# A change to a kernel

A Trainium2 kernel in raw Bass. Each change is traced through the code before it is run; then its result is given, and at the end why.

## The kernel

This version passes the check below. Parts that the changes do not touch are left out, as marked.

~~~python
from contextlib import ExitStack
import concourse.bass as bass
from concourse import mybir
F32 = mybir.dt.float32
F32R = mybir.dt.float32r
BF16 = mybir.dt.bfloat16
I32 = mybir.dt.int32
U32 = mybir.dt.uint32
ALU = mybir.AluOpType
ACT = mybir.ActivationFunctionType
AX = mybir.AxisListType
P = 128
LN_EPS = 1e-5
PARTS3 = ((0, 0), (0, 1), (1, 0))
def at_least(eng, sem, value):
# ... lines 16 to 31 stand in the diff
    def step(self, ins):
        ins.then_inc(self.sem, 1)
        self.n += 1
        self.eng.wait_ge(self.sem, self.base + self.n)
def norm_length(twice):
    return 15 + (twice > 0)
# ... lines 38 to 52 left out
        ins = dve.scalar_tensor_tensor(out=v[:, 0:twice], in0=a[:, 0:twice], scalar=LN_EPS, in1=v[:, 0:twice], op0=ALU.mult, op1=ALU.add)
# ... lines 54 to 64 left out
def norm_steps(dve, s, stats, mean, rstd, tmp, twice):
    for n in range(norm_length(twice)):
        s.step(norm_step(dve, n, stats, mean, rstd, tmp, twice))
def program(nc, A, out):
    NB, S, D = A["x"].shape
    assert S == P and D == 256
    KD = D // P
    ctx = ExitStack()
    def sb(name, shape, dt=F32, where=ctx, side="left"):
        return where.enter_context(nc.sbuf_tensor(name, shape, dt, side=side))
    def ps(name, shape, dt=F32, where=ctx):
        return where.enter_context(nc.psum_tensor(name, shape, dt))
    def sem(name, where=ctx):
        return where.enter_context(nc.semaphore(name))
    with ctx:
        x_sb = sb("x_sb", [P, NB, D])
        m1 = sorted_tokens(nc, A, NB, D)
        rows = sb("rows", [P, NB, m1["ROW"]])
        ctx_sb = rows[:, :, 0:D]
        ident = sb("ident", [P, P])
        gates = sb("gates", [P, 4])
        mean, rstd, stats = sb("mean", [P, 2 * NB]), sb("rstd", [P, 2 * NB]), sb("stats", [P, 2 * NB, 6])
        nt2 = [sb(f"norm_tmp{i}", [P, 2 * NB]) for i in range(3)]
        (x_mean, c_mean), (x_rstd, c_rstd) = ((t[:, 0:NB], t[:, NB:2 * NB]) for t in (mean, rstd))
        x_stats, c_stats = stats[:, 0:NB, :], stats[:, NB:2 * NB, :]
        nt = [t[:, 0:NB] for t in nt2]
# ... lines 91 to 97 stand in the diff
                      s1=sb("m0_s1", [P, NE + 1, KF], F32, early), s2=sb("m0_s2", [P, NE + 1, D], F32, early),
                      gamma=sb("m0_gamma", [P, KD], F32, early), beta=sb("m0_beta", [P, KD], F32, early),
                      router=sb("m0_router", [P, KD, NE], F32, early), zeros=sb("m0_zeros", [P, D], F32, early),
# ... lines 101 to 116 stand in the diff
    NH = 16
    HD = D // NH
    NG = 4
    NQK, NV = 3, 4
    NE, F = A["L0_ffn_expert_w1"].shape[:2]
    KF = F // P
    NHALF, NRAW = 2 * (NE + 1), 3
    w1t, w2t, s1, s2, ones, zeros, xg = (m0[n] for n in ("w1t", "w2t", "s1", "s2", "ones", "zeros", "xg"))
# ... lines 125 to 145 left out
        raw = [sb(f"t_raw{i}", [P, KF * D], F32, c) for i in range(NRAW)]
# ... lines 147 to 157 left out
        psX = ps("a0_psX", [P, 4, P], F32, c)
# ... lines 159 to 257 left out
                def step(t):
                    if due(t + 1):
                        below(t + 1)
                    if there(t + 3):
                        residual(t + 3)
# ... lines 263 to 309 left out
                def keep(h):
                    e, w, _ = half(h)
                    act.wait_ge(s["turned"], h + 1)
                    dst = w1t[:, e, :, :].rearrange("p k f -> p (k f)") if w == 0 else w2t[:, e, :, :].rearrange("p k f -> p (k f)")
                    act.activation(dst, psQ[:].rearrange("p a m t -> p (a m t)").bitcast(BF16), ACT.Copy).then_inc(s["kept"], 1)
# ... lines 315 to 385 left out
                def split(i):
                    dve.wait_ge(s["max_done"], 2 * i + 2)
                    if i == 0:
                        dve.wait_ge(s["zeroed"], 1)
                    at_least(dve, s["nmt_done"], i)
                    dve.tensor_copy(nmw[:, :, 0:NG], nmax[:]).then_inc(s["nm_hi"], 1)
                    dve.wait_ge(s["nm_hi"], i + 1)
                    dve.tensor_tensor(nmw[:, :, NG:2 * NG], nmax[:], nmw[:, :, 0:NG].bitcast(F32), ALU.subtract).then_inc(s["nm_done"], 1)
# ... lines 394 to 404 left out
                def statistics(i):
                    dve.wait_ge(s["x_done"], i + 1)
                    dve.bn_stats(x_stats[:, i, :], x_sb[:, i, :])
# ... lines 408 to 590 left out
def prefix_steps(dve, s, src, bufs, n):
    a, b = src, bufs[0]
    shift, turn = 1, 0
    while shift < n:
# ... lines 595 to 597 left out
        a, b = b, bufs[turn % 2]
# ... lines 599 to 605 stand in the diff
    NT = NB + NE
    SH = NE
    w1t, w2t, s1, s2, gamma, beta, router, ones, upper, xg = (
        m0[n] for n in ("w1t", "w2t", "s1", "s2", "gamma", "beta", "router", "ones", "upper", "xg"))
    yg = nc.dram_tensor("m0_expert_out", (NT * P, D), F32, kind="Internal").ap()
    n_sb = sb("m0_n", [P, NB, D], F32, over, "right")
    prob = sb("m0_prob", [P, NB], F32, over, "right")
    pos = sb("m0_pos", [P, NB], U32, over, "right")
    with ExitStack() as c:
# ... lines 615 to 632 stand in the diff
    with ExitStack() as c:
# ... lines 634 to 638 left out
        with nc.Block() as block:
            @block.vector
            def _(dve):
                k = Steps(dve, s["steps"])
# ... lines 643 to 650 left out
                def split(i, b):
                    dve.wait_ge(s["scaled"], i + 1)
                    k = Steps(dve, s["steps"], base + i)
                    k.step(dve.tensor_copy(hT[0][:, :, i, :], h[b][:]))
                    dve.tensor_tensor(hT[1][:, :, i, :], h[b][:], hT[0][:, :, i, :].bitcast(F32), ALU.subtract)\
                       .then_inc(s["split"], 1)
# ... lines 657 to 676 left out
            def _(pool):
                with pool.Fori(0, NB // 2) as i:
                    for b in range(2):
                        pool.wait_ge(s["normed"], i * 2 + b + 1)
                        pool.tensor_copy(n_sb[:, i * 2 + b, 0:D], n_t[b][:]).then_inc(s["kept"], 1)
# ... lines 682 to 710 left out
            def _(act):
                def scale(i, b, first=False):
# ... lines 713 to 722 left out
                    ins.then_inc(s["scaled"], 1)
                scale(0, 0, True)
                scale(1, 1, True)
                with act.Fori(1, NB // 2) as i:
                    for b in range(2):
                        scale(i * 2 + b, b)
def route_top1(nc, sb, ps, sem, NB, NE, NT, D, logits, prob, pos, owner, ones, upper, gates):
    with ExitStack() as c:
        best = sb("r0_best", [P, NB, 8], F32, c)
        index = sb("r0_index", [P, NB, 8], U32, c)
        shifted = sb("r0_shifted", [P, NB, NE], F32, c)
# ... lines 734 to 745 left out
        after = sb("r0_after", [P, NT, NE], F32, c)
# ... lines 747 to 749 left out
        s = {n: sem(f"r0_{n}", c) for n in "steps iota_done shifted_done exp_done hot_done ranked".split()}
        with nc.Block() as block:
# ... lines 752 to 757 stand in the diff
                act.activation(expd[:], shifted[:], ACT.Exp).then_inc(s["exp_done"], 1)
            @block.tensor
            def _(pe):
                pe.wait_ge(s["hot_done"], 1)
                flat = hot[:].rearrange("p b e -> p (b e)")
                pe.matmul(psR[:, 0, :], upper[:], flat, start=True, stop=True)
                pe.matmul(psR[:, 1, :], ones[:], flat, start=True, stop=True).then_inc(s["ranked"], 1)
            @block.vector
            def _(dve):
                k = Steps(dve, s["steps"])
# ... lines 768 to 798 left out
                k.step(dve.tensor_copy(pos[:], posf[:]))
                k.step(dve.tensor_tensor(after[:], iota[:].unsqueeze(2).to_broadcast([P, NT, NE]),
# ... lines 801 to 807 stand in the diff
        g = [sb(f"s0_g{i}", [P, KF, 2 * P], F32, c) for i in range(2)]
# ... lines 809 to 815 stand in the diff
                for i in range(NB):
                    pool.indirect_dma_start(xg, bass.IndirectOffsetOnAxis(ap=pos[:, i:i + 1], axis=0), n_sb[:, i, :], None)\
                        .then_inc(scattered, 16)
# ... lines 819 to 850 left out
            def _(act):
                def silu(i, b):
                    for q in range(NQ):
                        act.wait_ge(s["up"], i * NQ + q + 1)
                        at_least(act, s["g_lo"], (i - 2) * NQ + q + 1)
                        for j in range(2):
# ... lines 857 to 877 stand in the diff
                    at_least(dve, s["down"], (i - 1) * 2)
                    for q in range(NQ):
                        own = slice(2 * q, 2 * q + 2)
                        dve.wait_ge(s["silu"], i * NQ + q + 1)
                        dve.tensor_copy(gs[b][0][:, own, :], g[b][:, own, :]).then_inc(s["g_hi"], 1)
# ... lines 883 to 895 stand in the diff
        xin = [sb(f"e0_xin{i}", [P, D], F32, c) for i in range(NIN)]
        h = [sb(f"e0_h{i}", [P, KD, P], F32, c) for i in range(2)]
        hs = [[sb(f"e0_h{n}{i}", [P, KD, P], F32R, c) for n in ("hi", "lo")] for i in range(2)]
        u = [sb(f"e0_u{i}", [P, F], F32, c) for i in range(2)]
# ... lines 900 to 911 stand in the diff
        def steps(step):
# ... lines 913 to 916 left out
        with nc.Block() as block:
            @block.sync
            def _(sp):
# ... lines 920 to 928 left out
                def step(t):
                    if there(t - LAG_OUT):
                        store(t - LAG_OUT)
                    if there(t + NIN - 1):
                        load(t + NIN - 1)
# ... lines 934 to 939 stand in the diff
# ... lines 940 to 946 left out
                def up(j):
                    b = j % 2
                    e = pe.value_load(owner[0:1, j:j + 1], min_val=0, max_val=SH - 1)
                    pe.wait_ge(s["split"], j + 1)
                    at_least(pe, s["up_out"], j - 1)
                    for n, (a, part) in enumerate([(a, part) for a in range(KD) for part in range(2)]):
                        ins = pe.matmul(psH[b][:], hs[b][part][:, a, :], w1t[:, e, a, :], start=(n == 0), stop=(n == 2 * KD - 1))
                    ins.then_inc(s["up"], 1)
# ... lines 955 to 980 left out
            def _(act):
# ... lines 982 to 1002 left out
                def step(t):
                    if there(t):
                        scale(t)
                    if there(t - LAG_UP):
                        up_out(t - LAG_UP)
                    if there(t - LAG_TURN2):
                        silu(t - LAG_TURN2)
# ... lines 1010 to 1016 stand in the diff
                    at_least(dve, s["up"], j - 1)
                    k = Steps(dve, s["steps"], j)
                    k.step(dve.tensor_copy(hs[b][0][:], h[b][:]))
                    dve.tensor_tensor(hs[b][1][:], h[b][:], hs[b][0][:].bitcast(F32), ALU.subtract).then_inc(s["split"], 1)
# ... lines 1021 to 1024 left out
                    k = Steps(dve, s["steps2"], j)
                    k.step(dve.tensor_copy(gs[b][0][:], g[b][:]))
                    dve.tensor_tensor(gs[b][1][:], g[b][:], gs[b][0][:].bitcast(F32), ALU.subtract).then_inc(s["split2"], 1)
# ... lines 1028 to 1032 left out
                    dve.tensor_tensor(y[b][:], psY[b][:], s2[:, e, :], ALU.mult).then_inc(s["y_done"], 1)
                def step(t):
                    if there(t - LAG_OUT):
                        out(t - LAG_OUT)
                    if there(t - 1):
                        split(t - 1)
                    if there(t - LAG_TURN2 - 1):
                        split2(t - LAG_TURN2 - 1)
# ... lines 1041 to 1055 stand in the diff
    PAIRS = NB // 2
    scale = float(DH) ** -0.5
    with ExitStack() as c:
        wq, wk = ([w[:, n, :].rearrange("p (k n) -> p k n", k=KD) for n in range(2)] for w in (m["w1"], m["w2"]))
        nw = [sb(f"a1_nw{n}", [P, KD, NH, D], F32R, c) for n in ("hi", "lo")]
# ... lines 1061 to 1088 stand in the diff
                                         (bv[:], A["L1_xattn_bkv"][NI:2 * NI].rearrange("(h p) -> p h", p=P)),
# ... lines 1090 to 1094 left out
                            sp.dma_start(dst, src).then_inc(s["small_in"], 16)
                    sp.wait_ge(s["small_in"], 128)
                @block.tensor
# ... lines 1098 to 1118 stand in the diff
                        ins = pe.matmul(psB[:], bvw[:, h, :], rawo[:, h, :], start=(h == 0), stop=(h == NH - 1))
                    ins.then_inc(s["b_done"], 1)
# ... lines 1121 to 1185 stand in the diff
        kv = [sb(f"a1_kv{i}", [P, 2, D], F32, c) for i in range(2)]
        tok = [[sb(f"a1_tok{n}{i}", [P, 2, 2, D], F32R, c) for n in ("hi", "lo")] for i in range(2)]
        kvT = [[sb(f"a1_kvT{n}{i}", [P, KD, 2, 2, P], F32R, c) for n in ("hi", "lo")] for i in range(2)]
        q = [[sb(f"a1_q{n}{i}", [P, 2, P], F32R, c) for n in ("hi", "lo")] for i in range(2)]
        k_ = [[sb(f"a1_k{n}{i}", [P, 2, 2 * P], F32R, c) for n in ("hi", "lo")] for i in range(2)]
        probs = [sb(f"a1_probs{i}", [P, 2, 2 * P], F32, c) for i in range(2)]
        pT = [[sb(f"a1_pT{n}{i}", [P, 2, 2, 2, P], F32R, c) for n in ("hi", "lo")] for i in range(2)]
        u = [[sb(f"a1_u{n}{i}", [P, KD, 2 * P], F32R, c) for n in ("hi", "lo")] for i in range(2)]
# ... lines 1194 to 1198 left out
        psU = [ps(f"a1_psU{i}", [P, KD, 2 * P], F32, c) for i in range(2)]
# ... lines 1200 to 1206 stand in the diff
        UNITS = NU + LAG_Y
# ... lines 1208 to 1212 left out
            return 2 + sum(coming(m, TURN_AT) is not None for m in range(min(n, NU)))
# ... lines 1214 to 1221 stand in the diff
                                     (m["proj"][:], A["proj_T"].rearrange("(k p) e -> p k e", p=P)),
# ... lines 1223 to 1227 left out
                for e in range(NE):
# ... lines 1229 to 1233 left out
                    sp.dma_start(rows[:, 0:D].rearrange("(t p) d -> p t d", p=P), zeros[:].unsqueeze(1).to_broadcast([P, TP, D]))\
# ... lines 1235 to 1240 stand in the diff
            def _(pe):
# ... lines 1242 to 1327 left out
            def _(act):
# ... lines 1329 to 1357 left out
                def weigh(ch):
                    act.wait_ge(s["u_done"], ch + 1)
                    at_least(act, s["y_done"], ch - 1)
                    act.activation(u[ch % 2][0][:], psU[ch % 2][:], ACT.Copy).then_inc(s["u_hi"], 1)
# ... lines 1362 to 1368 stand in the diff
                for n in range(UNITS):
# ... lines 1370 to 1382 left out
                    if 0 <= n - NU - 1 < 2:
# ... lines 1384 to 1389 stand in the diff
                                   pattern=[[1, P]], channel_multiplier=-1).then_inc(s["m1_const"], 1)
# ... lines 1391 to 1403 left out
            def _(dve):
                def norm(b):
# ... lines 1406 to 1411 stand in the diff
                    ins.then_inc(s["centred"], 1)
# ... lines 1413 to 1455 left out
                def statistics(pair):
                    dve.wait_ge(s["x_done"], pair + 1)
                    for b in (2 * pair, 2 * pair + 1):
                        ins = dve.bn_stats(x_stats[:, b, :], x_sb[:, b, :])
                    ins.then_inc(s["stats_done"], 1)
# ... lines 1461 to 1467 stand in the diff
                    if n == 0:
                        dve.wait_ge(s["stats_done"], PAIRS - 1)
# ... lines 1470 to 1479 left out
                for n in range(UNITS):
# ... lines 1481 to 1495 left out
                        turn(n - LAG_T)
# ... lines 1497 to 1502 stand in the diff
                    if n in (NU, NU + 1, NU + 2):
# ... lines 1504 to 1509 left out
def sorted_tokens(nc, A, NB, D):
    NE = A["fc1_T"].shape[0]
    NTOK, ROW = NB * P, D + 16
    CAP = -(-(-(-NTOK * 2 // NE) * 5) // 4)
    NSLOT = NE * CAP
    return dict(NE=NE, CAP=CAP, ROW=ROW, xg=nc.dram_tensor("m1_sorted", (NSLOT + 2 * NTOK, ROW), F32, kind="Internal").ap(),
                yg=nc.dram_tensor("m1_results", (2 * NTOK + NSLOT, D), F32, kind="Internal").ap())
def feed_forward_1(nc, A, sb, ps, sem, NB, D, KD, x_sb, ident, gates, x_stats, x_mean, x_rstd, nt, m1, m, out):
    NE, CAP, ROW, xg, yg = (m1[n] for n in ("NE", "CAP", "ROW", "xg", "yg"))
    F, KS = A["fc1_T"].shape[2], A["sh1_T"].shape[1] // P
    NTOK, NSLOT = NB * P, NE * CAP
    PAIRS, NQ, KF, NT, HALF = NB // 2, KS // 2, F // P, CAP // P, CAP // 2
    NC, NG, NY, NI = 2 * KF, 4, 4, 4
    assert CAP % P == 0 and HALF <= 512 and KD * F == KF * D and NQ == NG
    rows_sb, b2s, ones, upper, b1, proj, pb, eb = (m[n] for n in ("rows", "b2s", "ones", "upper", "b1", "proj", "pb", "eb"))
    with ExitStack() as c:
        turned = sb("m1_turned", [P, 2 * KD * NB * P], F32R, c)
        hT = [turned[:, n * KD * NB * P:(n + 1) * KD * NB * P].rearrange("p (k b t) -> p k b t", k=KD, b=NB) for n in range(2)]
        w1 = [m["w1"][:, n, :].rearrange("p (k f) -> p k f", k=KD) for n in range(2)]
        w2 = [m["w2"][:, n, :].rearrange("p (k d) -> p k d", k=KS) for n in range(2)]
# ... lines 1530 to 1552 left out
        results = sb("f1_results", [P, NB, D], F32, c)
        index = [sb(f"f1_index{i}", [P, NT], U32, c) for i in range(NI)]
        psH = [ps(f"f1_psH{i}", [P, 4 * P], F32, c) for i in range(NQ)]
        psY = [ps(f"f1_psY{i}", [P, 2, D], F32, c) for i in range(2)]
        psX = [ps(f"f1_psX{i}", [P, 4 * P], F32, c) for i in range(2)]
# ... lines 1558 to 1560 left out
        marks, tot, pre0, pre1, rank, hots, own = (sb(f"r1_{n}", [P, 2, NB, NE], F32, c)
                                                   for n in "marks tot pre0 pre1 rank hots own".split())
        kept, least = sb("r1_kept", [P, NB, NE], F32, c), sb("r1_least", [P, NB, NE], F32, c)
        ws, wk = sb("r1_ws", [P, 2, NB], F32, c), sb("r1_wk", [P, 2, NB], F32, c)
# ... lines 1565 to 1569 left out
        at, has, lost = (sb(f"r1_{n}", [P, 2, NB], F32, c) for n in "at has lost".split())
# ... lines 1571 to 1579 left out
        bits_of = lambda r: bits[:, r, :].unsqueeze(2).to_broadcast([P, CANDS, NE])
# ... lines 1581 to 1588 stand in the diff
                 "indexed x_biased combined out_done").split()
        s = {n: sem(f"f1_{n}", c) for n in names}
        w1_in, w2_in, x_in = ([sem(f"f1_{n}_in{i}", c) for i in range(2)] for n in ("w1", "w2", "x"))
        y_out = [sem(f"f1_y_out{i}", c) for i in range(NY)]
        scattered = [[sem(f"f1_scattered{n}{h}", c) for h in range(2)] for n in range(2)]
        GROUPS = 4
        gathered = [[sem(f"f1_gathered{n}{j}", c) for j in range(GROUPS)] for n in range(2)]
        PG = NB // GROUPS
        xg_t = xg[0:NSLOT].rearrange("(e t p) d -> e p t d", p=P, t=NT)
        yg_b = yg[0:2 * NTOK].rearrange("(n b p) d -> n p b d", p=P, n=2)
        flat = lambda t: t[:].rearrange("p a n -> p (a n)")
# ... lines 1600 to 1615 left out
        with nc.Block() as block:
# ... lines 1617 to 1669 left out
            def _(pe):
# ... lines 1671 to 1678 stand in the diff
                        t = 2 * q + j
# ... lines 1680 to 1714 left out
                turn_row(1)
# ... lines 1716 to 1727 stand in the diff
                            up(i + 1, q)
# ... lines 1729 to 1906 left out
                k = Steps(dve, s["steps"])
                def split(i, q):
                    dve.wait_ge(s["g_hi"], i * NQ + q + 1)
                    dve.tensor_tensor(gs[i % 2][1][:, 2 * q:2 * q + 2, :], g[q % 2], gs[i % 2][0][:, 2 * q:2 * q + 2, :].bitcast(F32),
                                      ALU.subtract).then_inc(s["g_lo"], 1)
                def keep(i, j):
                    n = 2 * i + j
                    dve.wait_ge(s["down"], n + 1)
                    dve.scalar_tensor_tensor(out=x_sb[:, n, :], in0=psY[j][:, 0, :], scalar=gates[:, 3:4], in1=x_sb[:, n, :],
                                             op0=ALU.mult, op1=ALU.add).then_inc(s["kept"], 1)
# ... lines 1917 to 1920 left out
                    dve.tensor_tensor(hT[1][:, :, i, :], psN(i), hT[0][:, :, i, :].bitcast(F32), ALU.subtract).then_inc(s["h_lo"], 1)
# ... lines 1922 to 2049 left out
                    dve.tensor_tensor(y[n % NY][:], psY[n % 2][:, 0, :], xb2[:, e, :], ALU.add).then_inc(s["y_done"], 1)
# ... lines 2051 to 2113 left out
    A = {k[3:]: nc.dram_tensor(k, v.shape, mybir.dt.from_np(v.dtype), kind="ExternalInput").ap() for k, v in arrays.items()}
# ... lines 2115 to 2117 left out
~~~

## The check

Each version is built for the chip and then run in the instruction-level simulator with its race detector on. The run must end, and the outputs must be finite and agree with the reference within bounds. A version can fail by a data race, a semaphore race, a deadlock, NaN or inf, wrong values, a read of memory that it has not written, or a refusal by the build. The simulator fills memory that was never written with NaN and refuses most reads of bytes that still belong to an earlier tile. The race detector takes semaphore waits and drains, with what follows from them, as order. Queue order serves between TensorE's matmuls and transposes, except in the row-tile case below; on another engine it does not order a compute instruction's write after an earlier compute instruction's read, whatever the distance. It also counts as data races, when nothing orders them, two engines on one PSUM bank and 32-partition quadrant, reads included; two matmuls from different row tiles of one tiling mode into one bank and quadrant; and two Pool instructions in which different Q7 cores both read or both write the same 16 partitions, the cores being counted from each operand's start partition. A wait on an engine's compute instruction covers its earlier compute instructions. Most reads of SBUF or PSUM bytes last written under another tensor's name are refused, padding included.

## Change 1, to the kernel above

~~~diff
--- before.py
+++ after.py
@@ -16,16 +16,13 @@
     if isinstance(value, int) and value <= 0:
         return
     eng.wait_ge(sem, value)
-def recycle(nc):
+def recycle(nc, pool):
     used = sorted(x for x in nc.released_uncleared_semaphores)
-    with nc.Block() as block:
-        @block.gpsimd
-        def _(pool):
-            start = 0
-            for n in range(1, len(used) + 1):
-                if n == len(used) or used[n] != used[n - 1] + 1:
-                    pool.sem_clear(range(used[start], used[n - 1] + 1))
-                    start = n
+    start = 0
+    for n in range(1, len(used) + 1):
+        if n == len(used) or used[n] != used[n - 1] + 1:
+            pool.sem_clear(range(used[start], used[n - 1] + 1))
+            start = n
 class Steps:
     def __init__(self, eng, sem, base=0):
         self.eng, self.sem, self.base, self.n = eng, sem, base, 0
@@ -91,7 +88,7 @@
         g = dict(nc=nc, A=A, sb=sb, ps=ps, sem=sem, NB=NB, D=D, KD=KD, x_sb=x_sb, ctx_sb=ctx_sb, ident=ident,
                  gates=gates, x_mean=x_mean, x_rstd=x_rstd, c_mean=c_mean, c_rstd=c_rstd,
                  x_stats=x_stats, c_stats=c_stats, nt=nt)
-        with ExitStack() as over, ExitStack() as early:
+        with ExitStack() as over, ExitStack() as ahead, ExitStack() as early:
             NE, F, _ = A["L0_ffn_expert_w1"].shape
             KF = F // P
             m0 = dict(w1t=sb("m0_w1t", [P, NE + 1, KD, F], F32R, early), w2t=sb("m0_w2t", [P, NE + 1, KF, D], F32R, early),
@@ -101,16 +98,14 @@
                       ones=sb("m0_ones", [P, P], F32, early), upper=sb("m0_upper", [P, P], F32, early),
                       xg=nc.dram_tensor("m0_sorted", ((NB + NE) * P, D), F32, kind="Internal").ap())
             attention_0(**g, m0=m0)
-            recycle(nc)
-            begun = mixture_0(**g, over=over, m0=m0, both=(stats[:], mean[:], rstd[:], [t[:] for t in nt2]))
+            begun = mixture_0(**g, over=over, ahead=ahead, m0=m0, both=(stats[:], mean[:], rstd[:], [t[:] for t in nt2]))
             early.close()
             KS, NE1 = A["sh1_T"].shape[1] // P, m1["NE"]
             assert A["L1_xattn_Wq"].shape[1] == KS * P
             m = dict(rows=rows, w1=sb("a1_wq", [P, 2, KD * KS * P], F32R), w2=sb("a1_wk", [P, 2, KS * D], F32R),
                      b2s=sb("m1_b2s", [P, D]), ones=sb("m1_ones", [P, P]), upper=sb("m1_upper", [P, P]), b1=sb("m1_bs1", [P, KS]),
                      pb=sb("m1_pb", [P, NE1]), eb=sb("m1_eb", [P, NE1]), proj=sb("m1_proj", [P, KD, NE1]))
-            attention_1(**g, over=over, begun=begun, m1=m1, m=m)
-        recycle(nc)
+            attention_1(**g, ahead=ahead, begun=begun, m1=m1, m=m)
         feed_forward_1(nc, A, sb, ps, sem, NB, D, KD, x_sb, ident, gates, x_stats, x_mean, x_rstd, nt, m1, m, out)
 def attention_0(nc, A, sb, ps, sem, NB, D, KD, x_sb, ctx_sb, ident, gates, x_mean, x_rstd, c_mean, c_rstd,
                 x_stats, c_stats, nt, m0):
@@ -599,7 +594,7 @@
         shift *= 2
     return a
 def mixture_0(nc, A, sb, ps, sem, NB, D, KD, x_sb, ctx_sb, ident, gates, x_mean, x_rstd, c_mean, c_rstd,
-              x_stats, c_stats, nt, over, m0, both):
+              x_stats, c_stats, nt, over, ahead, m0, both):
     NE = A["L0_ffn_expert_w1"].shape[0]
     F = A["L0_ffn_expert_w1"].shape[1]
     KF = F // P
@@ -615,18 +610,18 @@
         logits = sb("m0_logits", [P, NB, NE], F32, c)
         owner = sb("m0_owner", [P, NT], I32, c)
         scattered = sem("m0_scattered")
-        sh = sb("m0_shared", [P, NB, D], F32, c)
         with ExitStack() as turned:
             hT = [sb(f"m0_hT{n}", [P, KD, NB, P], F32R, turned) for n in ("hi", "lo")]
             token_norms(nc, sb, ps, sem, NB, D, KD, x_sb, ident, x_mean, x_rstd, both, n_sb, hT,
                         logits, router, gamma, beta, NE, "m0", NB)
             route_top1(nc, sb, ps, sem, NB, NE, NT, D, logits, prob, pos, owner, ones, upper, gates)
-            shared_ternary(nc, sb, ps, sem, NB, D, KD, KF, SH, hT, w1t, w2t, s1, sh, n_sb, pos, xg, scattered)
-        weights = dict(q=sb("a1_rawq", [P, KD, A["L1_xattn_Wq"].shape[1]], F32, over, "right"),
-                       kv=sb("a1_rawkv", [P, KD, A["L1_xattn_Wkv"].shape[1]], F32, over, "right"))
-        loaded = {n: sem(f"a1w_{n}_in", over) for n in weights}
-        expert_tiles(nc, sb, ps, sem, NB, NT, D, KD, KF, SH, x_sb, sh, s2, s1, w1t, w2t, gamma, beta, ident, owner,
-                     xg, yg, gates, scattered, A, weights, loaded)
+            shared_ternary(nc, sb, ps, sem, NB, D, KD, KF, SH, hT, w1t, w2t, s1, s2, gates, x_sb, n_sb, pos, xg, scattered)
+        weights = dict(q=sb("a1_rawq", [P, KD, A["L1_xattn_Wq"].shape[1]], F32, ahead, "right"),
+                       kv=sb("a1_rawkv", [P, KD, A["L1_xattn_Wkv"].shape[1]], F32, ahead, "right"),
+                       o=sb("a1_rawo", [P, A["L1_xattn_Wo"].shape[0] // P, D], F32, ahead, "right"))
+        loaded = {n: sem(f"a1w_{n}_in", ahead) for n in weights}
+        expert_tiles(nc, sb, ps, sem, NB, NT, D, KD, KF, SH, s2, s1, w1t, w2t, gamma, beta, ident, owner,
+                     xg, yg, scattered, A, weights, loaded)
     return dict(n_sb=n_sb, prob=prob, pos=pos, yg=yg, weights=weights, loaded=loaded)
 def token_norms(nc, sb, ps, sem, NB, D, KD, x_sb, ident, x_mean, x_rstd, norms, n_sb, hT,
                 logits, router, gamma, beta, NE, tag, twice):
@@ -752,6 +747,7 @@
             @block.gpsimd
             def _(pool):
                 pool.iota(iota_i[:], pattern=[[1, NT]], base=0, channel_multiplier=0).then_inc(s["iota_done"], 1)
+                recycle(nc, pool)
             @block.scalar
             def _(act):
                 act.wait_ge(s["shifted_done"], 1)
@@ -801,7 +797,7 @@
                                          end[:].unsqueeze(1).to_broadcast([P, NT, NE]), ALU.is_ge))
                 k.step(dve.tensor_reduce(nown[:], after[:], AX.X, ALU.add))
                 k.step(dve.tensor_scalar(owner[:], nown[:], float(NE - 1), None, ALU.min))
-def shared_ternary(nc, sb, ps, sem, NB, D, KD, KF, SH, hT, w1t, w2t, s1, sh, n_sb, pos, xg, scattered):
+def shared_ternary(nc, sb, ps, sem, NB, D, KD, KF, SH, hT, w1t, w2t, s1, s2, gates, x_sb, n_sb, pos, xg, scattered):
     with ExitStack() as c:
         NQ = KF // 2
         PAIRS = NB // 2
@@ -809,7 +805,9 @@
         gs = [[sb(f"s0_g{n}{i}", [P, KF, 2 * P], F32R, c) for n in ("hi", "lo")] for i in range(2)]
         psH = [[ps(f"s0_psH{i}{q}", [P, 2, 2 * P], F32, c) for q in range(NQ)] for i in range(2)]
         psY = [ps(f"s0_psY{i}", [P, D], F32, c) for i in range(2)]
-        s = {n: sem(f"s0_{n}", c) for n in "up silu g_hi g_lo down kept".split()}
+        s2g = sb("s0_s2g", [P, D], F32, c)
+        y = [sb(f"s0_y{j}", [P, D], F32, c) for j in range(2)]
+        s = {n: sem(f"s0_{n}", c) for n in "up silu g_hi g_lo down kept s2g added".split()}
         with nc.Block() as block:
             @block.gpsimd
             def _(pool):
@@ -857,21 +855,11 @@
                             t = 2 * q + j
                             ins = act.activation(g[b][:, t, :], psH[b][q][:, j, :], ACT.Silu, scale=s1[:, SH, t:t + 1])
                         ins.then_inc(s["silu"], 1)
-                def keep(i):
-                    for j in range(2):
-                        act.wait_ge(s["down"], i * 2 + j + 1)
-                        act.activation(sh[:, i * 2 + j, :], psY[j][:], ACT.Copy).then_inc(s["kept"], 1)
                 silu(0, 0)
                 silu(1, 1)
-                for b in range(2):
-                    keep(b)
-                    silu(b + 2, b)
-                with act.Fori(1, PAIRS // 2 - 1) as i:
+                with act.Fori(1, PAIRS // 2) as i:
                     for b in range(2):
-                        keep(i * 2 + b)
-                        silu(i * 2 + b + 2, b)
-                for b in range(2):
-                    keep(PAIRS - 2 + b)
+                        silu(i * 2 + b, b)
             @block.vector
             def _(dve):
                 def split(i, b):
@@ -883,13 +871,25 @@
                         dve.wait_ge(s["g_hi"], i * NQ + q + 1)
                         dve.tensor_tensor(gs[b][1][:, own, :], g[b][:, own, :], gs[b][0][:, own, :].bitcast(F32), ALU.subtract)\
                            .then_inc(s["g_lo"], 1)
-                for i in range(4):
-                    split(i, i % 2)
-                with dve.Fori(2, PAIRS // 2) as i:
-                    for b in range(2):
-                        split(i * 2 + b, b)
-def expert_tiles(nc, sb, ps, sem, NB, NT, D, KD, KF, SH, x_sb, sh, s2, s1, w1t, w2t, gamma, beta, ident, owner,
-                 xg, yg, gates, scattered, A, weights, loaded):
+                def keep(i):
+                    for j in range(2):
+                        n = 2 * i + j
+                        dve.wait_ge(s["down"], n + 1)
+                        at_least(dve, s["added"], n - 1)
+                        dve.tensor_tensor(y[j][:], psY[j][:], s2g[:], ALU.mult).then_inc(s["kept"], 1)
+                    for j in range(2):
+                        n = 2 * i + j
+                        dve.wait_ge(s["kept"], n + 1)
+                        dve.tensor_tensor(x_sb[:, n, :], x_sb[:, n, :], y[j][:], ALU.add).then_inc(s["added"], 1)
+                dve.tensor_scalar(s2g[:], s2[:, SH, :], gates[:, 2:3], None, ALU.mult).then_inc(s["s2g"], 1)
+                dve.wait_ge(s["s2g"], 1)
+                for i in range(PAIRS + 1):
+                    if i < PAIRS:
+                        split(i, i % 2)
+                    if i > 0:
+                        keep(i - 1)
+def expert_tiles(nc, sb, ps, sem, NB, NT, D, KD, KF, SH, s2, s1, w1t, w2t, gamma, beta, ident, owner,
+                 xg, yg, scattered, A, weights, loaded):
     F = KF * P
     with ExitStack() as c:
         NIN = 4
@@ -900,12 +900,11 @@
         g = [sb(f"e0_g{i}", [P, KF, P], F32, c) for i in range(2)]
         gs = [[sb(f"e0_g{n}{i}", [P, KF, P], F32R, c) for n in ("hi", "lo")] for i in range(2)]
         y = [sb(f"e0_y{i}", [P, D], F32, c) for i in range(2)]
-        s2g = sb("e0_s2g", [P, D], F32, c)
         psA = [ps(f"e0_psA{i}", [P, KD, P], F32, c) for i in range(2)]
         psH = [ps(f"e0_psH{i}", [P, F], F32, c) for i in range(2)]
         psT = [ps(f"e0_psT{i}", [P, KF, P], F32, c) for i in range(2)]
         psY = [ps(f"e0_psY{i}", [P, D], F32, c) for i in range(2)]
-        names = "turned scaled steps steps2 split up up_out turned2 silu split2 down y_done out0 out1 shared_in s2g".split()
+        names = "turned scaled steps steps2 split up up_out turned2 silu split2 down y_done out0 out1".split()
         s = {n: sem(f"e0_{n}", c) for n in names}
         x_in, y_out = [sem(f"e0_in{i}", c) for i in range(NIN)], [s["out0"], s["out1"]]
         LAG_UP, LAG_TURN2, LAG_DOWN, LAG_OUT = 2, 4, 6, 7
@@ -934,6 +933,7 @@
                     if t == 8:
                         sp.dma_start(weights["kv"][:], A["L1_xattn_Wkv"].rearrange("(k p) n -> p k n", p=P)).then_inc(loaded["kv"], 16)
                         sp.dma_start(weights["q"][:], A["L1_xattn_Wq"].rearrange("(k p) n -> p k n", p=P)).then_inc(loaded["q"], 16)
+                        sp.dma_start(weights["o"][:], A["L1_xattn_Wo"].rearrange("(h p) n -> p h n", p=P)).then_inc(loaded["o"], 16)
                 steps(step)
             @block.tensor
             def _(pe):
@@ -1010,7 +1010,6 @@
                 steps(step)
             @block.vector
             def _(dve):
-                dve.tensor_scalar(s2g[:], s2[:, SH, :], gates[:, 2:3], None, ALU.mult).then_inc(s["s2g"], 1)
                 def split(j):
                     b = j % 2
                     dve.wait_ge(s["scaled"], j + 1)
@@ -1041,15 +1040,10 @@
                 steps(step)
             @block.gpsimd
             def _(pool):
-                pool.wait_ge(s["s2g"], 1)
-                with pool.Fori(0, NB) as i:
-                    pool.tensor_tensor(sh[:, i, :], sh[:, i, :], s2g[:], ALU.mult).then_inc(s["shared_in"], 1)
-                    pool.wait_ge(s["shared_in"], i * 2 + 1)
-                    pool.tensor_tensor(x_sb[:, i, :], x_sb[:, i, :], sh[:, i, :], ALU.add).then_inc(s["shared_in"], 1)
                 for b in range(2):
                     pool.wait_ge(y_out[b], NT // 2 * 16)
 def attention_1(nc, A, sb, ps, sem, NB, D, KD, x_sb, ctx_sb, ident, gates, x_mean, x_rstd, c_mean, c_rstd,
-                x_stats, c_stats, nt, over, begun, m1, m):
+                x_stats, c_stats, nt, ahead, begun, m1, m):
     DH = 128
     NI = A["L1_xattn_Wq"].shape[1]
     NH = NI // DH
@@ -1061,28 +1055,30 @@
         bq, bk = sb("a1_bq", [P, NH], F32, c), sb("a1_bk", [P, NH], F32, c)
         bo = sb("a1_bo", [P, D], F32, c)
         gam, bet = sb("a1_gam", [P, 2, D], F32, c), sb("a1_bet", [P, 2, D], F32, c)
+        results, prob, pos, yg = (begun[n] for n in ("n_sb", "prob", "pos", "yg"))
+        gathered = [sem(f"e0_gathered{i}") for i in range(NB)]
+        READY = 4
+        def gather(pool, i):
+            pool.indirect_dma_start(results[:, i, :], None, yg, bass.IndirectOffsetOnAxis(ap=pos[:, i:i + 1], axis=0)).then_inc(gathered[i], 16)
+        def combine(dve, i, combined):
+            dve.wait_ge(gathered[i], 16)
+            dve.scalar_tensor_tensor(out=x_sb[:, i, :], in0=results[:, i, :], scalar=prob[:, i:i + 1],
+                                     in1=x_sb[:, i, :], op0=ALU.mult, op1=ALU.add).then_inc(combined, 1)
         with ExitStack() as r:
-            rawq, rawkv = begun["weights"]["q"], begun["weights"]["kv"]
-            n_sb, prob, pos, yg = (begun[n] for n in ("n_sb", "prob", "pos", "yg"))
-            gathered = [sem(f"e0_gathered{i}") for i in range(NB)]
-            rawo = sb("a1_rawo", [P, NH, D], F32, r)
-            wo = [sb(f"a1_wo{n}", [P, NH, D], F32R, r) for n in ("hi", "lo")]
-            vT = [sb(f"a1_vT{n}", [P, NH, D], F32R, r) for n in ("hi", "lo")]
+            rawq, rawkv, rawo = (begun["weights"][n] for n in ("q", "kv", "o"))
+            vT = sb("a1_vT", [P, NH, D], F32, r)
             bv = sb("a1_bv", [P, NH], F32, r)
             bvw = sb("a1_bvw", [P, NH, P], F32, r)
             psW = [ps(f"a1_psW{i}", [P, 2, D], F32, r) for i in range(2)]
             psN = [ps(f"a1_psN{i}", [P, KD, D], F32, r) for i in range(3)]
             psB = ps("a1_psB", [P, D], F32, r)
-            names = ("o_in small_in scaled q_hi k_hi o_hi o_lo steps combined bv_wide v_turned v_hi v_lo n_done n_hi n_lo "
-                     "b_done b_sum").split()
+            names = "small_in q_hi k_hi steps combined stats_done bv_wide v_turned v_done n_done n_hi n_lo b_done b_sum".split()
             s = {n: sem(f"a1w_{n}", r) for n in names}
-            q_in, kv_in = begun["loaded"]["q"], begun["loaded"]["kv"]
+            q_in, kv_in, o_in = (begun["loaded"][n] for n in ("q", "kv", "o"))
             flat = lambda t: t.rearrange("p a n -> p (a n)")
-            two = lambda t, j: t[:, 2 * j:2 * j + 2, :]
             with nc.Block() as block:
                 @block.sync
                 def _(sp):
-                    sp.dma_start(rawo[:], A["L1_xattn_Wo"].rearrange("(h p) n -> p h n", p=P)).then_inc(s["o_in"], 16)
                     with nc.allow_non_contiguous_dma(reason="a few hundred small parameters"):
                         for dst, src in ((bq[:], A["L1_xattn_bq"].rearrange("(h p) -> p h", p=P)),
                                          (bk[:], A["L1_xattn_bkv"][0:NI].rearrange("(h p) -> p h", p=P)),
@@ -1098,21 +1094,19 @@
                 def _(pe):
                     pe.wait_ge(kv_in, 16)
                     for j in range(NH // 2):
-                        at_least(pe, s["v_lo"], j - 1)
+                        at_least(pe, s["v_done"], j - 1)
                         for t in range(2):
                             for a in range(KD):
                                 cols = slice(NI + (2 * j + t) * DH, NI + (2 * j + t + 1) * DH)
                                 ins = pe.transpose(psW[j % 2][:, t, a * P:(a + 1) * P], rawkv[:, a, cols], ident[:])
                         ins.then_inc(s["v_turned"], 1)
-                    pe.wait_ge(s["o_lo"], 1)
+                    pe.wait_ge(o_in, 16)
                     for h in range(NH):
                         if h % 2 == 0:
-                            pe.wait_ge(s["v_lo"], h // 2 + 1)
+                            pe.wait_ge(s["v_done"], h // 2 + 1)
                         at_least(pe, s["n_lo"], h - 2)
                         for a in range(KD):
-                            for n, (x, y) in enumerate(PARTS3):
-                                ins = pe.matmul(psN[h % 3][:, a, :], vT[x][:, h, a * P:(a + 1) * P], wo[y][:, h, :],
-                                                start=(n == 0), stop=(n == 2))
+                            ins = pe.matmul(psN[h % 3][:, a, :], vT[:, h, a * P:(a + 1) * P], rawo[:, h, :], start=True, stop=True)
                         ins.then_inc(s["n_done"], 1)
                     pe.wait_ge(s["bv_wide"], 1)
                     for h in range(NH):
@@ -1121,65 +1115,54 @@
                 @block.scalar
                 def _(act):
                     act.wait_ge(q_in, 16)
-                    act.activation(rawq[:], rawq[:], ACT.Copy, scale=scale).then_inc(s["scaled"], 1)
-                    act.wait_ge(s["scaled"], 1)
-                    act.activation(flat(wq[0][:]), flat(rawq[:]), ACT.Copy).then_inc(s["q_hi"], 1)
+                    act.activation(flat(wq[0]), flat(rawq[:]), ACT.Copy, scale=scale).then_inc(s["q_hi"], 1)
                     for j in range(NH // 2):
                         act.wait_ge(s["v_turned"], j + 1)
-                        act.activation(two(vT[0], j), psW[j % 2][:], ACT.Copy).then_inc(s["v_hi"], 1)
-                    act.wait_ge(s["o_in"], 16)
-                    act.activation(flat(wo[0][:]), flat(rawo[:]), ACT.Copy).then_inc(s["o_hi"], 1)
+                        act.activation(vT[:, 2 * j:2 * j + 2, :], psW[j % 2][:], ACT.Copy).then_inc(s["v_done"], 1)
                     act.wait_ge(kv_in, 16)
-                    act.activation(wk[0][:], rawkv[:, :, 0:NI], ACT.Copy).then_inc(s["k_hi"], 1)
+                    act.activation(wk[0], rawkv[:, :, 0:NI], ACT.Copy).then_inc(s["k_hi"], 1)
                     for h in range(NH):
                         act.wait_ge(s["n_done"], h + 1)
                         act.activation(nw[0][:, :, h, :], psN[h % 3][:], ACT.Copy).then_inc(s["n_hi"], 1)
                 @block.gpsimd
                 def _(pool):
-                    for i in range(NB):
-                        pool.indirect_dma_start(n_sb[:, i, :], None, yg, bass.IndirectOffsetOnAxis(ap=pos[:, i:i + 1], axis=0))\
-                            .then_inc(gathered[i], 16)
+                    for i in range(READY):
+                        gather(pool, i)
                     pool.wait_ge(s["small_in"], 128)
                     pool.tensor_copy(bvw[:], bv[:].unsqueeze(2).to_broadcast([P, NH, P])).then_inc(s["bv_wide"], 1)
                 @block.vector
                 def _(dve):
-                    def combine(i):
-                        dve.wait_ge(gathered[i], 16)
-                        dve.scalar_tensor_tensor(out=x_sb[:, i, :], in0=n_sb[:, i, :], scalar=prob[:, i:i + 1],
-                                                 in1=x_sb[:, i, :], op0=ALU.mult, op1=ALU.add).then_inc(s["combined"], 1)
-                    def statistics(i):
-                        dve.wait_ge(s["combined"], i + 1)
-                        return dve.bn_stats(x_stats[:, i, :], x_sb[:, i, :])
                     def product(h):
                         dve.wait_ge(s["n_hi"], h + 1)
                         dve.tensor_tensor(nw[1][:, :, h, :], psN[h % 3][:], nw[0][:, :, h, :].bitcast(F32), ALU.subtract)\
                            .then_inc(s["n_lo"], 1)
                     k = Steps(dve, s["steps"])
                     dve.wait_ge(s["q_hi"], 1)
-                    dve.tensor_tensor(flat(wq[1][:]), flat(rawq[:]), flat(wq[0][:]).bitcast(F32), ALU.subtract)
-                    for j in range(NH // 2):
-                        dve.wait_ge(s["v_hi"], j + 1)
-                        dve.tensor_tensor(two(vT[1], j), psW[j % 2][:], two(vT[0], j).bitcast(F32), ALU.subtract).then_inc(s["v_lo"], 1)
-                    dve.wait_ge(s["o_hi"], 1)
-                    dve.tensor_tensor(flat(wo[1][:]), flat(rawo[:]), flat(wo[0][:]).bitcast(F32), ALU.subtract).then_inc(s["o_lo"], 1)
+                    dve.scalar_tensor_tensor(out=flat(wq[1]), in0=flat(rawq[:]), scalar=scale, in1=flat(wq[0]).bitcast(F32),
+                                             op0=ALU.mult, op1=ALU.subtract)
                     dve.wait_ge(s["k_hi"], 1)
-                    dve.tensor_tensor(wk[1][:], rawkv[:, :, 0:NI], wk[0][:].bitcast(F32), ALU.subtract)
-                    for i in range(NB):
-                        combine(i)
-                        if i > 0:
-                            statistics(i - 1)
-                        if i % 2 == 1:
-                            product(i // 2)
-                    k.step(statistics(NB - 1))
-                    norm_steps(dve, k, x_stats, x_mean, x_rstd, nt, NB)
+                    dve.tensor_tensor(wk[1], rawkv[:, :, 0:NI], wk[0].bitcast(F32), ALU.subtract)
+                    for i in range(READY):
+                        combine(dve, i, s["combined"])
+                    for i in range(READY):
+                        dve.wait_ge(s["combined"], i + 1)
+                        ins = dve.bn_stats(x_stats[:, i, :], x_sb[:, i, :])
+                    ins.then_inc(s["stats_done"], 1)
+                    product(0)
+                    dve.wait_ge(s["stats_done"], 1)
+                    ready = (x_stats[:, 0:READY, :], x_mean[:, 0:READY], x_rstd[:, 0:READY], [t[:, 0:READY] for t in nt], 0)
+                    for n in range(norm_length(0)):
+                        k.step(norm_step(dve, n, *ready))
+                        if n % 2 == 1 and n // 2 + 1 < NH:
+                            product(n // 2 + 1)
                     dve.wait_ge(s["small_in"], 128)
                     dve.tensor_scalar(bq[:], bq[:], scale, None, ALU.mult)
                     dve.wait_ge(s["b_done"], 1)
                     dve.tensor_tensor(bo[:], psB[:], bo[:], ALU.add).then_inc(s["b_sum"], 1)
                     dve.wait_ge(s["b_sum"], 1)
                     dve.tensor_scalar(bo[:], bo[:], gates[:, 1:2], None, ALU.mult)
-        over.close()
-        raw = [sb("d_raw1", [P, KD * A["sh1_T"].shape[1]], F32, c), sb("d_raw2", [P, A["sh2_T"].shape[0] // P * D], F32, c)]
+        ahead.close()
+        raw = [results[:].rearrange("p b d -> p (b d)")[:, n * KD * NI:(n + 1) * KD * NI] for n in range(2)]
         NE, CAP, ROW, xg, yg = (m1[n] for n in ("NE", "CAP", "ROW", "xg", "yg"))
         zeros, spare = sb("a1_zeros", [P, D], F32, c), sb("a1_spare", [P, NE * CAP // P, ROW - D], I32, c)
         centred = sb("a1_centred", [P, 2, D], F32, c)
@@ -1200,7 +1183,7 @@
         psY = ps("a1_psY", [P, 2, D], F32, c)
         names = ("centred normed resid kv_turned kv_hi kv_lo tok_hi tok_lo k_done k_hi k_lo q_done q_hi q_lo s_done max_done "
                  "exp_done rsum_done p_done t_done pt_hi pt_lo u_done u_hi u_lo y_done x_done const_done zeroed w1_in w2_in w_hi "
-                 "m1_in m1_const stats_done chain").split()
+                 "m1_in m1_const stats_done chain combined entered links").split()
         s = {n: sem(f"a1_{n}", c) for n in names}
         LAG_S, LAG_T, LAG_U, LAG_Y = 1, 2, 4, 5
         NCH = NU
@@ -1214,8 +1197,6 @@
         with nc.Block() as block:
             @block.sync
             def _(sp):
-                sp.dma_start(raw[0][:].rearrange("p (k f) -> p k f", k=KD), A["sh1_T"].rearrange("(k p) f -> p k f", p=P)).then_inc(s["w1_in"], 16)
-                sp.dma_start(raw[1][:].rearrange("p (k d) -> p k d", d=D), A["sh2_T"].rearrange("(k p) d -> p k d", p=P)).then_inc(s["w2_in"], 16)
                 with nc.allow_non_contiguous_dma(reason="a few hundred small parameters"):
                     for dst, src in ((m["b1"][:], A["L1_ffn_sh1_b"].rearrange("(k p) -> p k", p=P)),
                                      (m["b2s"][:], A["L1_ffn_sh2_b"].partition_broadcast(P)),
@@ -1235,6 +1216,9 @@
                       .then_inc(s["zeroed"], 16)
                     sp.dma_start(yg[e * RT * P:(e + 1) * RT * P].rearrange("(t p) d -> p t d", p=P),
                                  zeros[:].unsqueeze(1).to_broadcast([P, RT, D])).then_inc(s["zeroed"], 16)
+                sp.wait_ge(s["combined"], NB - READY)
+                sp.dma_start(raw[0].rearrange("p (k f) -> p k f", k=KD), A["sh1_T"].rearrange("(k p) f -> p k f", p=P)).then_inc(s["w1_in"], 16)
+                sp.dma_start(raw[1].rearrange("p (k d) -> p k d", d=D), A["sh2_T"].rearrange("(k p) d -> p k d", p=P)).then_inc(s["w2_in"], 16)
                 sp.wait_ge(s["zeroed"], NE * 48)
                 sp.wait_ge(s["m1_in"], 80)
             @block.tensor
@@ -1362,7 +1346,7 @@
                 def round_weights(w):
                     act.wait_ge(s["w1_in" if w == 0 else "w2_in"], 16)
                     act.wait_ge(s["q_done"], NU)
-                    act.activation(m["w1" if w == 0 else "w2"][:, 0, :], raw[w][:], ACT.Copy).then_inc(s["w_hi"], 1)
+                    act.activation(m["w1" if w == 0 else "w2"][:, 0, :], raw[w], ACT.Copy).then_inc(s["w_hi"], 1)
                 for b in range(2):
                     stage_kv(b)
                     stage_tokens(b)
@@ -1384,6 +1368,9 @@
                         round_weights(n - NU - 1)
             @block.gpsimd
             def _(pool):
+                for i in range(READY, NB):
+                    gather(pool, i)
+                recycle(nc, pool)
                 pool.memset(m["ones"][:], 1.0).then_inc(s["m1_const"], 1)
                 pool.wait_ge(s["m1_const"], 1)
                 pool.affine_select(out=m["upper"][:], in_=m["ones"][:], compare_op=ALU.is_gt, fill=0.0, base=0,
@@ -1406,6 +1393,8 @@
                     at_least(dve, s["kv_turned"], b - 1)
                     at_least(dve, s["tok_lo"], b - 1)
                     at_least(dve, s["normed"], b)
+                    if b >= READY:
+                        dve.wait_ge(s["links"], norm_length(0))
                     for m, (src, mean) in enumerate(((ctx_sb, c_mean), (x_sb, x_mean))):
                         ins = dve.scalar_tensor_tensor(out=centred[:, m, :], in0=src[:, b, :], scalar=mean[:, b:b + 1],
                                                        in1=gam[:, m, :], op0=ALU.subtract, op1=ALU.mult)
@@ -1461,7 +1450,19 @@
                 def lower_weights(w):
                     dve.wait_ge(s["w_hi"], w + 1)
                     own = m["w1" if w == 0 else "w2"]
-                    dve.tensor_tensor(own[:, 1, :], raw[w][:], own[:, 0, :].bitcast(F32), ALU.subtract)
+                    dve.tensor_tensor(own[:, 1, :], raw[w], own[:, 0, :].bitcast(F32), ALU.subtract)
+                rest = slice(READY, NB)
+                entry = (x_stats[:, rest, :], x_mean[:, rest], x_rstd[:, rest], [t[:, rest] for t in nt], 0)
+                def enter(b):
+                    combine(dve, b, s["combined"])
+                    dve.wait_ge(s["combined"], b - READY + 1)
+                    dve.bn_stats(x_stats[:, b, :], x_sb[:, b, :]).then_inc(s["entered"], 1)
+                def entry_link(n):
+                    if n == 0:
+                        dve.wait_ge(s["entered"], NB - READY)
+                    else:
+                        dve.wait_ge(s["links"], n)
+                    norm_step(dve, n, *entry).then_inc(s["links"], 1)
                 DONE = NB - 2
                 before = (x_stats[:, 0:DONE, :], x_mean[:, 0:DONE], x_rstd[:, 0:DONE], [t[:, 0:DONE] for t in nt], 0)
                 def chain(n):
@@ -1497,6 +1498,12 @@
                     if n >= NH + LAG_Y - 1 and (n - LAG_Y + 1) % NH == 0:
                         residual((n - LAG_Y + 1) // NH - 1)
                         statistics((n - LAG_Y + 1) // NH - 1)
+                    if n < 4:
+                        for b in range(READY + 3 * n, READY + 3 * n + 3):
+                            enter(b)
+                    elif n < 7:
+                        for step in range((n - 4) * 5, min((n - 3) * 5, norm_length(0))):
+                            entry_link(step)
                     if n in (NU - 3, NU - 2, NU - 1):
                         for step in range((n - NU + 3) * 5, min((n - NU + 4) * 5, norm_length(0))):
                             chain(step)
@@ -1581,8 +1588,8 @@
         psL = psY[0][:, 1, 0:NB * NE].rearrange("p (b e) -> p b e", e=NE)
         psC = psX[0][:, 0:CANDS * NE].rearrange("p (c e) -> p c e", e=NE)
         psR = psX[1][:].rearrange("p (n m b e) -> p n m b e", n=2, m=2, e=NE)
-        LAST, SLOTS = NB - 2, 4
-        banks = (psX[0][:, 0:D], psX[1][:, 0:D], psY[1][:, 0, :], psH[NQ - 1][:, 0:D])
+        LAST, SLOTS = NB - 2, 3
+        banks = (psX[0][:, 0:D], psX[1][:, 0:D], psY[1][:, 0, :])
         psN = lambda i: banks[i % SLOTS].rearrange("p (a t) -> p a t", a=KD)
         names = ("row_done n_turned h_done h_hi h_lo scored up gelu g_hi g_lo down kept steps iota_done bits_done biased sigmoid counted count_out marked ranked "
                  "placed tagged b_in turned xt_hi xt_lo w1_hi w1_lo w2_hi w2_lo xup xgelu xg_hi xg_lo xdown y_done "
@@ -1671,8 +1678,6 @@
                 def up(i, q):
                     if q == 0:
                         pe.wait_ge(s["h_lo"], 2 * i + 2)
-                    if (i, q) == (0, NQ - 1):
-                        pe.wait_ge(s["h_lo"], NB)
                     at_least(pe, s["gelu"], (i - 1) * NQ + q + 1)
                     tiles = slice(2 * i, 2 * i + 2)
                     for j in range(2):
@@ -1716,12 +1721,10 @@
                 for i in range(2, NB):
                     turn_row(i)
                     score(i - 2)
-                    if i in (9, 13):
-                        up(0, (i - 9) // 4)
+                    if i in (3, 6, 9, 12):
+                        up(0, i // 3 - 1)
                 score(NB - 2)
                 score(NB - 1)
-                for q in range(2, NQ):
-                    up(0, q)
                 for i in range(PAIRS):
                     for q in range(NQ):
                         if i + 1 < PAIRS:
~~~

### Trace

1. Hunks in diff order.
- `recycle`: no own Block; emits `sem_clear` on the Pool stream passed in. New stack `ahead`; both outer recycles go.
- `mixture_0`: `sh` dropped; raw weights q, kv and new `o` (right side, `ahead`).
- `route_top1`: Pool recycles after iota.
- `shared_ternary`: `keep` moves from ScalarE to VectorE, adding into `x_sb` through `s0_s2g`, `s0_y0/1`; semaphores `s2g`, `added`.
- `expert_tiles`: Pool's shared add removed; SP loads `weights["o"]` at t == 8.
- `attention_1`, first block: fp32 `vT` and `rawo`; gathers 0..3 only; norm of 4 columns with `twice` 0. `raw` becomes views of `results`.
- Second block: gathers 4..15, recycle, `enter`, `entry_link`, late weight loads.
- `feed_forward_1`: SLOTS 4 to 3, `up(0, q)` at i = 3, 6, 9, 12.

2. Sizes. `range(READY + 3n, +3)` for n < 4 covers 4..15, so NB = 16. `m["w1"]` holds KD·KS·P and `m["w2"]` KS·D, with KS·P = NI. The loop in `product` uses NH = NI/128. NU is not printed. `results` holds 4096 fp32 columns; two slices of KD·NI = 2·NI each fit exactly if NI = 1024, so KS = NH = 8; the rearranges k = 2 and d = 256 then give 2048. The f1 assertion NQ = KS/2 = NG = 4 confirms it.

3. Recycle in `route_top1`. Could a clear meet a live wait? The set is taken when Pool's code is traced: semaphores already released, those of attention_0 and token_norms. Route's own are live and excluded; the next allocation comes after this block. The clear follows an earlier block's end, the same boundary the old recycle block relied on. The second recycle sees route, shared, expert, a1w and `loaded` names; `gathered` and `m0_scattered` sit in ctx and are never released. Y stores are awaited by `pool.wait_ge(y_out[b], ...)`, `small_in` at 128, and q, kv, o at 16. Closed.

4. Semaphore supply. Attention_1's own set is no longer cleared before f1. That is roughly 46 names plus 16 `gathered`, against 63 for f1; the Trainium skill gives 256 on the core, of which some are reserved. The attention_0 count is left out, but it is cleared before shared_ternary. No shortage shows.

5. Shared `keep`. i = 0: down ≥ 1, mult y[0], kept 1; down ≥ 2, mult y[1], kept 2; then adds after kept 1 and 2. n = 2 waits added ≥ 1 and n = 3 waits added ≥ 2, exactly the last readers of y[0] and y[1]. Last, n = 31 would exceed NB: PAIRS = 8 gives n up to 15, added ≥ 14, also exact. `kept` still counts one per token, so PE's reuse of psY keeps its meaning, now after the VectorE read. `s2g` is awaited at 1.

6. Can it circle? VectorE runs split 0, split 1, keep 0, split 2, keep 1. Split 1 needs up of pair 1, whose psH is the other buffer; keep 0 needs down 0, which needs only split 0. Split 2 wants down ≥ 2, already met. down 1 needs keep 0, which comes before split 2. ScalarE does silu 0, 1, then Fori 1..3: pairs 2..7, g_lo (i−2)·NQ+q+1, positive. PE lines are left out; neither up(i+1)-first nor down-first order blocks here.

7. s2 and gates are now read one block earlier than before. Their loading lines are left out; expert_tiles read s2 with no printed wait of its own, and s1 from the same early stack is already read here. Nothing printed contradicts it. `x_sb` has no other user in this block.

8. Space. During shared, −16 KiB for `sh`, +3 KiB. During expert tiles, −16 +8 −1 KiB. In the first a1 block wo, second vT go. Later `n_sb` stays 16 KiB on the right while two 8 KiB raws disappear: only prob and pos, 128 B per partition, are extra. `ahead` lies above `over`'s tiles, so its close is last-in first-out.

9. First a1 block. PE j = 2 waits v_done ≥ 1, freeing psW[0]; h = 0 waits v_done 1, h = 6 waits 4. psN[h%3] waits n_lo ≥ h−2. ScalarE: q_hi, four v_done, k_hi, then n_hi. VectorE: q_hi, k_hi, combines 0..3, product 0, then odd n = 1..13 give products 1..7. All eight are issued and each steps on n_hi, no cycle. fp32 with fp32 operands are legal together; `scalar_tensor_tensor` computes rawq·scale − hi, the proper low part. Each psN half is a closed start/stop matmul, so clearing the bank's bits harms nothing already written.

10. Does `twice` = 0 change values? The old call had NB and one more step, `v = a*LN_EPS + v`. Steps 38 to 52 are mostly left out, but this term adds about 1e-5 of the variance, moving rstd about 5e-6 relative. The shift is small against ordinary bounds, though the split products show care for precision, and routing could in principle notice it. A residual risk, not a demonstrated failure.

11. Second block. n = 0 enters 4, 5, 6; n = 3 enters 13, 14, 15; each waits gathered[b] ≥ 16, then combined b−3. n = 4, 5, 6 issue links 0..4, 5..9, 10..14; link 0 waits entered ≥ 12, link n waits links ≥ n. `norm(b)` for b ≥ 4 waits links ≥ 15. If VectorE met norm(4) before the end of n = 6 it would hang. Two batches are staged in the prologue, and eight units serve two batches, so batch 4 belongs to pair 2, unit 16, and would be turned around unit 8 or after. The exact TURN_AT is left out; the spacing fits. residual(0) comes at n = 12, after all enters.

12. Overwriting `results`: SP waits combined ≥ 12 before both loads; tokens 0..3 were consumed in the previous block with their waits. The name stays m0_n. ScalarE reads raw only after w1_in or w2_in, at NU+1 onward. SP's earlier issues need nothing from raw. The chain at NU−3 rewrites mean and tmp long after links 15 was awaited.

13. f1: bank i%3. turn_row(i+1), reusing the slot of i−2, presumably needs h_lo ≥ i−1 itself, so it finds the slot free. `up(0,0)` after i = 3 waits h_lo ≥ 2, and psH[3] is no longer a slot, so its removed wait guards nothing. `gelu` order counts are unchanged: up still increments for q = 0..3.

14. Forecast: no certain failure appears. The riskiest access is the weight load over `results`, closed by `sp.wait_ge(s["combined"], NB - READY)`. Remaining doubts are the unseen norm placement and the small `twice` shift.

Verdict before the run: it passes the check (chance of passing: 77 in 100).

### Result

The version produced NaN or inf.

~~~text
NonfiniteError: m1_results has 32768 nan elements, 100% of the runs that the gather moves
~~~

## Trying a fix

The message counts 32768 NaN elements in m1_results, all that one gather moves: 128 rows of 256. The change put the gather into the function `gather(pool, i)`, whose source is the free name `yg`. Python looks that name up at the call. Gathers 0 to 3 are traced while `yg` is `begun["yg"]`, that is m0_expert_out. Then `NE, CAP, ROW, xg, yg = (m1[n] ...)` rebinds `yg` to m1_results, and `gather(pool, i)` for READY to NB - 1 reads that tensor, which holds no expert output of layer 0 and at that point unwritten NaN. The old gathers were all traced before the rebinding. A repair must tie every gather to m0_expert_out. Naming `begun["yg"]` in the function does this and leaves m1's `yg` to the zeroing. No printed line rebinds `results`, `prob`, `pos` or `gathered`.

~~~diff
--- before.py
+++ after.py
@@ -1060,5 +1060,5 @@
         READY = 4
         def gather(pool, i):
-            pool.indirect_dma_start(results[:, i, :], None, yg, bass.IndirectOffsetOnAxis(ap=pos[:, i:i + 1], axis=0)).then_inc(gathered[i], 16)
+            pool.indirect_dma_start(results[:, i, :], None, begun["yg"], bass.IndirectOffsetOnAxis(ap=pos[:, i:i + 1], axis=0)).then_inc(gathered[i], 16)
         def combine(dve, i, combined):
             dve.wait_ge(gathered[i], 16)
~~~

All sixteen gathers now read m0_expert_out, whose stores Pool awaited in the block of `expert_tiles`, so tokens 4 to 15 receive finite rows and the read no longer meets the zeroing of m1_results. No space, semaphore or count changes. The early stop may have hidden a second fault: the unseen place of `norm(4)` against the fifteen links, the three PSUM slots of `feed_forward_1`, or the small shift from `twice` 0. These remain moderate risks. Chance of passing: 82 in 100.

The patched version failed with a semaphore race.

~~~text
SemaphoreRace: Pool (I-13643) clears semaphore 149:a1_m1_in from 64 to 0 but is not ordered after these increments of it, which may then land after it:
  SP (I-8685) (incremented it to 16)
  SP (I-8686) (incremented it to 32)
  SP (I-8687) (incremented it to 48)
  SP (I-8688) (incremented it to 64)
~~~

### A second try, on top of the first

The first fault is gone: the run now gets past the gathers of m1_results, and a second fault that it hid shows. Pool clears semaphore 149, a1_m1_in, from 64 to 0 while four SP increments of 16, which Pool never waited for, may still land. SP needs 80 for `sp.wait_ge(s["m1_in"], 80)`. The clear is the added `recycle(nc, pool)` after the gathers in attention_1. It clears every number in `nc.released_uncleared_semaphores`, and 149 was among them though a1 holds it. Likely it was released and cleared once, given out again, and still listed. A wait on Pool would not do, since the clear would still wipe a live count. The repair can clear where no phase's semaphores are live and all increments are behind a block end: after attention_1, before feed_forward_1 allocates.

~~~diff
--- before.py
+++ after.py
@@ -107,4 +107,8 @@
                      pb=sb("m1_pb", [P, NE1]), eb=sb("m1_eb", [P, NE1]), proj=sb("m1_proj", [P, KD, NE1]))
             attention_1(**g, ahead=ahead, begun=begun, m1=m1, m=m)
+        with nc.Block() as block:
+            @block.gpsimd
+            def _(pool):
+                recycle(nc, pool)
         feed_forward_1(nc, A, sb, ps, sem, NB, D, KD, x_sb, ident, gates, x_stats, x_mean, x_rstd, nt, m1, m, out)
 def attention_0(nc, A, sb, ps, sem, NB, D, KD, x_sb, ctx_sb, ident, gates, x_mean, x_rstd, c_mean, c_rstd,
@@ -1371,5 +1375,4 @@
                 for i in range(READY, NB):
                     gather(pool, i)
-                recycle(nc, pool)
                 pool.memset(m["ones"][:], 1.0).then_inc(s["m1_const"], 1)
                 pool.wait_ge(s["m1_const"], 1)
~~~

Attention_1's semaphores are released and its DMAs awaited before the clear, the place the passing kernel used, and the block end orders it before feed_forward_1. The recycle in `route_top1` stays, since the run got past it. Supply should hold: attention_1 already allocated its set before the removed clear, and feed_forward_1 now finds more numbers cleared. What remains unproved is the late norm links, the three slots of feed_forward_1 and the bounds with `twice` 0. Chance of passing: 80 in 100.

The patched version passed the check.

The patched version passed; it was not run on a chip. The runs confirm the source of the gathers and a second `recycle` that reached a live semaphore. They do not show how 149 came into the list: "given out again, and still listed" is a guess about unprinted allocator code. The second try says that the run "gets past the gathers of m1_results"; in that version no gather reads `m1_results`, since the first patch turned them all to `m0_expert_out`. It also asks for a place where no phase's semaphores are live. The new place does not quite give that: `gathered` and `m0_scattered` are still held there, but the phases that wait on them have ended. The two patches together cure both faults. The second does not mend the list; it only moves the clear to where a listed number has no pending increment. It gives up clearing inside `attention_1`'s Pool stream and restores a separate block; the one in `route_top1` stays.

## Why change 1 failed

The first fault turns on Python's late binding: a closure looks up a free name when it is called, not when it is defined.

On a chip (not run) tokens of batches 4 to 15 would be combined with zeros or stale DRAM bytes instead of expert outputs, so results would be wrong there too.

The second fault has its own rule. A clear must be ordered after the increments and the waits of the use that it ends, and before the increments of the next use. Queue order on Pool gives no order against SP's DMA completions. The run showed that `nc.released_uncleared_semaphores` could name a number in use by the block being traced, so being in that list is not proof that nothing uses it. The old `recycle(nc)` stood in a block of its own after `attention_1`, where the block end ordered that phase first.

The trace in hindsight. Steps 11 and 12 followed these gathers. Step 11 says "each waits gathered[b] ≥ 16", and step 12 checks who overwrites `results`. Neither asked which DRAM tensor the gather reads. The diff prints the definition with a free `yg`, the unchanged rebinding line just below the new `raw`, and the late calls, so this fault could be read off before the run.

Step 3 closed the second recycle too early. It took the cleared numbers to belong to finished phases alone, and the run showed `a1_m1_in` among them. How the list is kept is not printed, so that number could not be predicted. The exposure could be seen: the clear had moved from a block of its own into one whose semaphores were counting, with no wait on them.

A smaller error: step 4's "roughly 46 names" recounts to 39 in the list printed for the second block. Step 10 left the `twice` = 0 shift open as a risk; it stands in the patched version, which agreed with the reference within bounds.

To carry over. When a change moves calls of a nested helper to a later place in the same function, resolve each free name of the helper at every call, looking for a rebinding in between. Then check that the DRAM tensor it really reads has been written. When it moves a semaphore clear into a running block, ask what orders the clear after each increment and wait of the use that it ends, and before the increments of the next use, whatever a list of released numbers says.
